# A change to a kernel

A Trainium2 kernel in raw Bass. Each change is traced through the code before it is run; then its result is given, and at the end why.

## The inputs

From the reference program:

~~~python
kernel_name = 'mk_flamingo_gated_d2_seqx_r4_f535c4'
~~~

The reference program's inputs, by name, type and shape:

~~~text
x: float32 [8, 512, 256]
ctx_1024: float32 [8, 1601, 256]
mask_BxSxS2_ff0: float32 [8, 512, 1601]
mask_1x1xSxS2_if1: int32 [1, 1, 512, 1601]
g_xattn: float32 [2]
g_ffn: float32 [2]
L0_xattn_W_q: float32 [256, 256]
L0_xattn_W_k: float32 [256, 256]
L0_xattn_W_v: float32 [256, 256]
L0_ffn_Wq: float32 [256, 1024]
L0_ffn_bq: float32 [1024]
L0_ffn_Wk: float32 [256, 1024]
L0_ffn_bk: float32 [1024]
L0_ffn_Wv: float32 [256, 1024]
L0_ffn_bv: float32 [1024]
L0_ffn_Wr: float32 [256, 16]
L0_ffn_br: float32 [16]
L0_ffn_Wo: float32 [256, 256]
L0_ffn_bo: float32 [256]
L1_xattn_w_q: float32 [256, 256]
L1_xattn_b_q: float32 [256]
L1_xattn_w_k: float32 [256, 256]
L1_xattn_b_k: float32 [256]
L1_xattn_w_v: float32 [256, 256]
L1_xattn_b_v: float32 [256]
L1_xattn_w_o: float32 [256, 256]
L1_xattn_b_o: float32 [256]
L1_ffn_w_gate: float32 [256, 8]
L1_ffn_b_gate: float32 [8]
L1_ffn_W1: float32 [8, 256, 1024]
L1_ffn_b1: float32 [8, 1024]
L1_ffn_W2: float32 [8, 1024, 256]
L1_ffn_b2: float32 [8, 256]
~~~

## The kernel

This version passes the check below. Parts that the changes do not touch are left out, as marked.

~~~python
from collections import namedtuple
from contextlib import ExitStack
import numpy as np
import concourse.bass as bass
from concourse import mybir
from concourse.bass import IndirectOffsetOnAxis
F32 = mybir.dt.float32
BF16 = mybir.dt.bfloat16
I32 = mybir.dt.int32
U32 = mybir.dt.uint32
ALU = mybir.AluOpType
ACT = mybir.ActivationFunctionType
AX = mybir.AxisListType
B, S, C, D = 8, 512, 1601, 256
P = 128
QT = S // P
KD = D // P
CT = -(-C // P)
# ... lines 19 to 42 left out
NT = TOK // P
# ... lines 44 to 47 left out
TE = NT - QT
# ... lines 49 to 52 left out
MB, F0, F1, F2, SB, VB = (0, 1), 2, 3, 4, (5, 6), 7
# ... lines 54 to 64 left out
U_SB = [79 + 5 * k + 3 * (k >= 4) for k in range(8)]
U_TB = [U_SB[i // 2] + 6 + 2 * (i % 2) for i in range(16)]
U_PVB, U_OB, U_LC = (U_SB[3] + 11, U_SB[7] + 11), (132, 133), 135
U_QG, U_XC, U_QC = (136, 138), (143, 146), (150, 152)
U_S = [141, 144, 147, 149] + [154 + 12 * t + d for t in range(3) for d in (0, 3, 6, 8)]
U_T = [U_S[4 * t + 3] + 4 + 2 * j for t in range(QT) for j in range(4)]
U_PV = [199 + 13 * c // 10 for c in range(2 * CT)]
N_LO = 6
Plan = namedtuple("Plan", "SC OA LB XB RL K V QB KB VB LA XA SB TB PVB OB LC QG XC QC S T PV wrap ctx")
LOOP = Plan(SC=12, OA=U_OA, LB=U_LB, XB=U_XB, RL=U_RL, K=U_K, V=U_V, QB=U_QB, KB=U_KB, VB=U_VB, LA=U_LA, XA=U_XA,
            SB=U_SB, TB=U_TB, PVB=U_PVB, OB=U_OB, LC=U_LC, QG=U_QG, XC=U_XC, QC=U_QC, S=U_S, T=U_T, PV=U_PV,
            wrap=NU, ctx=170)
O_SB = [111 + 3 * k + 3 * (k >= 4) for k in range(8)]
FIRST = Plan(SC=49, OA=(75, 77), LB=79, XB=(86, 88), RL=92, K=[78, 80, 94, 96, 98, 99, 100, 101],
             V=[79, 81, 82, 90, 93, 95, 97], QB=(104, 105), KB=(106, 107), VB=(108, 109), LA=0, XA=(7, 9),
             SB=O_SB, TB=[O_SB[i // 2] + 6 + 2 * (i % 2) for i in range(16)], PVB=(O_SB[3] + 11, O_SB[7] + 11),
             OB=(150, 151), LC=153, QG=(10, 12), XC=(161, 163), QC=(165, 167),
             S=[14, 15, 16, 17, 18, 19, 20, 21, 26, 27, 28, 29, 34, 35, 36, 37],
             T=[22, 23, 24, 25, 30, 31, 32, 33, 38, 39, 40, 41, 43, 44, 45, 46],
             PV=[48 + c for c in range(2 * CT)], wrap=0, ctx=0)
SECOND = FIRST._replace(LA=100, XA=(112, 115), QG=(153, 155),
                        S=[168, 170, 172, 174] + [178 + 10 * t + d for t in range(3) for d in (0, 2, 4, 6)],
                        T=[178 + 10 * t + 2 * j for t in range(QT) for j in range(4)],
                        PV=[216 + c for c in range(sum(u < NU for u in U_PV))], ctx=180)
# ... lines 89 to 109 left out
def m_ring(bb, g):
    if bb == 0 and g == 0:
        return MB + SB
    return MB_END if bb == B - 1 and g else MB
def s_bank(v):
    return SB[v % 2]
def ring_a(n, i):
    return (MB + (F0, F1))[i % 4] if n == 0 else (F0, F1)[i % 2]
def turn_a_bank(n, i):
    return (F2, SB[0])[i % 2] if n == 0 else F2
def k_bank(n, u):
    return (MB if n == 0 else (F0, F1))[u % 2]
def v_bank(n, i):
    return (SB if n == 0 else (F1, F0))[i % 2]
def kb_bank(n, m):
    return (MB if n == 0 else (F0, F1))[m]
def vb_bank(n, m):
    return (SB if n == 0 else (F0, F1))[m]
def ring_b(n, i):
    return ((F0, F1), MB)[i // 2 % 2][i % 2] if n == 0 else (F0, F1)[i % 2]
def turn_b_bank(n, i):
    return (F2, SB[0])[i % 2] if n == 0 else F2
def weigh_b_bank(n, p):
    return SB[1] if n == 0 and p == 0 else F2
# ... lines 134 to 139 left out
def norm_d(n):
    return 4 * n + 7 if n < B - 2 else 3 * B + n
# ... lines 142 to 144 left out
def flamingo(nc, a):
    ctx_stack = ExitStack()
    with ctx_stack:
# ... lines 148 to 151 left out
        PS = ctx_stack.enter_context(nc.psum_tensor("PS", [P, 8, 512], F32))
        ident = sb("ident", [P, P], F32)
        identb = sb("identb", [P, P], BF16)
# ... lines 155 to 220 left out
        R = 47536 - 1024 + 1088
        reg = sb("reg", [P, R], F32)
        regAB = reg[:, 0:R_AB]
        take = carve(regAB, R_AB)
        eA = [take([C], F32) for _ in range(2)]
# ... lines 226 to 229 left out
        ptB = [take([QT, S], F32) for _ in range(2)]
        pB = [take([S], F32) for _ in range(4)]
# ... lines 232 to 238 left out
        ks = [take([GH, C], BF16) for _ in range(2)]
        qs = [take([GH, S], BF16) for _ in range(3)]
        mraw = regC[:, 0:CT * S].bitcast(I32).rearrange("p (c q) -> p c q", c=CT)
        pr = [take([S], F32) for _ in range(RING)]
        at = 2 * GH * C // 2 + 3 * GH * S // 2
        eA0 = eA + [regC[:, at + i * C:at + (i + 1) * C] for i in range(2)]
        maskT = take([CT, S], BF16)
# ... lines 246 to 257 left out
        kr = [take([M_N + 1], F32) for _ in range(2)]
        kp = [take([3, M_N + 2], BF16) for _ in range(2)]
# ... lines 260 to 264 left out
        ohr = [take([NT, P], BF16) for _ in range(2)]
# ... lines 266 to 268 left out
        tot = take([TE, NE], F32)
        inc = [take([TE, NE], F32) for _ in range(2)]
        pick = take([NT, NE], F32)
        over = take([TE, NT - 1], F32)
        rk, rq, rr, pmr = (take([NT], F32) for _ in range(4))
# ... lines 274 to 278 left out
        tiles, tbase, tend, used = (take([NE], F32) for _ in range(4))
# ... lines 280 to 286 left out
        raw, here, head, stand, final, empty = (take([NJ], F32) for _ in range(6))
# ... lines 288 to 298 left out
        ys = [take([NH, D], F32) for _ in range(2)]
        w1 = [take([KD, FF], F32) for _ in range(WB)]
        w2 = [take([FM, D], F32) for _ in range(WB)]
        b1 = [take([FM], F32) for _ in range(WB)]
        b2 = [take([D], F32) for _ in range(WB)]
        xs = [take([NH, RW], F32) for _ in range(XB)]
        xsT = [take([KD, TS], F32) for _ in range(2)]
# ... lines 306 to 349 left out
        def _(sp):
# ... lines 351 to 368 left out
            def gather_heads(n):
                sp.wait_ge(v_idx, n + 1)
                sp.nop(nofuse=True)
                _, heads = nc.values_load_multi_w_load_instructions(
# ... lines 373 to 447 left out
            def fill(b, u):
                n, e = b + 1, b - 1
                if e >= 0:
# ... lines 451 to 454 left out
                    if u == 28:
                        sp.wait_ge(v_xn, 4 * norm_d(e) + 4)
# ... lines 457 to 527 left out
        def _(pool):
            pool.memset(ident[:], 0.0).then_inc(g_set, 1)
            pool.memset(identb[:], 0.0).then_inc(g_set, 1)
# ... lines 531 to 550 left out
            for m in (ident, identb):
# ... lines 552 to 555 left out
            def root(L):
                pool.wait_ge(v_var, L + 1)
# ... lines 558 to 566 left out
            def give_out(b, u):
                e = b - 1
                if u == 5:
                    pool.wait_ge(v_ao, NG * (e + 1))
                    pool.tensor_tensor(ao, ao, bvC[:].unsqueeze(1).broadcast_to([P, QT, D]), ALU.add).then_inc(g_ab, 1)
                if u == U_LD + 3:
                    root(norm_d(e))
            def keep_residual(b):
                pool.wait_ge(v_oB, QT * (b + 1))
                if b:
                    pool.wait_ge(x_stored, 16 * b)
                    pool.wait_ge(v_xn, 4 * norm_d(b - 1) + 4)
                pool.tensor_tensor(xc, xw, boC[:].unsqueeze(1).broadcast_to([P, QT, D]), ALU.add).then_inc(g_xc, 1)
            def prepare(n, u, p):
                if u == p.LB + 3:
                    root(norm_b(n))
                if u == p.XB[0] + 1:
                    pool.wait_ge(v_xn, 4 * norm_b(n) + 4)
                    pool.tensor_tensor(xw, xw, boB[:].unsqueeze(1).broadcast_to([P, QT, D]), ALU.add).then_inc(g_xb, 1)
# ... lines 586 to 681 left out
        def _(act):
# ... lines 683 to 685 left out
            def evac_xT(L, k):
                act.wait_ge(pe_xT, 2 * L + k + 1)
# ... lines 688 to 735 left out
            def give_out(b, u):
                e = b - 1
                for k in range(KD):
# ... lines 739 to 741 left out
                    if u == U_XD[k] + 1:
                        evac_xT(norm_d(e), k)
# ... lines 744 to 746 left out
            def prepare(n, u, p):
# ... lines 748 to 775 left out
                        high_k(n, i)
                for i in range(16):
                    if u == p.SB[i // 2] + 2 + i % 2:
                        exp_b(n, i)
                for i in range(16):
                    if u == p.TB[i] + 1:
                        evac_pb(n, i)
            def start_next(m, u, p):
                for k in range(KD):
                    if u == p.XA[k] + 1:
                        evac_xT(norm_a(m), k)
                    if u == p.QG[k] + 1:
                        evac_qg(m, k)
                for i in range(16):
                    if u == p.T[i] + 1:
                        evac_pa(m, i)
                for t in range(QT):
                    if u == p.S[4 * t + 3] + 2:
                        exp_a(m, t)
            def copy_rows(bb, g):
                act.wait_ge(pe_mT, NG * bb + g + 1)
                act.activation(mrow[:], PS[0:3 * GH, MB[0], 0:S // 2].bitcast(BF16), ACT.Copy).then_inc(a_mrow, 1)
            def evac_o(bb, g):
                act.wait_ge(pe_pv, UN * bb + CT * (g + 1))
                act.activation(oc, PS[:, VB, :], ACT.Copy).then_inc(a_oc, 1)
            def attend(b, u):
                n = b + 1
                g, v = u // UN, u % UN
                if v == MT[g]:
                    if g < NG - 1:
                        copy_rows(b, g + 1)
                    elif n < B:
                        copy_rows(n, 0)
                r = rows(v // GH)
                act.wait_ge(pe_st, NU * b + u + 1)
                past(act, pe_pv, UN * b + (u - RING) // GH + 1)
                act.activation(pr[u % RING][0:r, :], PS[0:r, s_bank(v), :], ACT.Exp).then_inc(a_expC, 1)
                if v == 2 and g:
                    evac_o(b, g - 1)
            for w in range(W_END):
                prepare(0, w, FIRST)
                start_next(0, w, FIRST)
                start_next(1, w, SECOND)
                if w == 42:
                    set_gains()
                if w == W_ROWS + 2:
                    copy_rows(0, 0)
            for b in range(B + 1):
                for u in range(NU):
                    if b < B:
                        attend(b, u)
                    if b >= 1 and u == 2:
                        evac_o(b - 1, NG - 1)
                    if b >= 1:
                        give_out(b, u)
                    if b + 1 < B:
                        prepare(b + 1, u, LOOP)
                    if b + 2 < B:
                        start_next(b + 2, u, LOOP)
            def hidden(j):
                par = j % WB
                act.wait_ge(w1_loaded[par], 32 * (j // WB + 1))
                for m in range(FM):
                    bank, at = h_place(j, m)
                    act.wait_ge(pe_h, HBK * j + m // (FM // HBK) + 1)
                    act.activation(hT[:, m, :], PS[:, bank, at:at + TS], ACT.Relu,
                                   bias=b1[par][:, m:m + 1]).then_inc(a_h, 1)
            for j in range(ET):
                hidden(j)
        @block.tensor
        def _(pe):
            mm, tr = nc.tensor.matmul, nc.tensor.transpose
            FB = (F0, F1)
            def nothing():
                pass
            pe.wait_ge(ld["a"], 16)
            for m in range(KD):
                for k in range(KD):
                    last = mm(PS[:, m, 0:D], qgA[:, k, m * P:(m + 1) * P], qgA[:, k, D:2 * D],
                              start=k == 0, stop=k == KD - 1)
# ... lines 856 to 862 stand in the diff
                    last = tr(PS[:, F2, t * P:(t + 1) * P], xn[:, t, k * P:(k + 1) * P], ident[:])
                last.then_inc(pe_xT, 1)
            def project_qg(n, LA, m, piece):
                pe.wait_ge(a_xT, 2 * LA + 2)
                past(pe, v_oB, QT * (n - 1) + 2 * m + 2 if n else 0)
                for k in range(KD):
                    last = mm(PS[:, FB[m], :], gA[:, k, m * P:(m + 1) * P], xT[:, k, :],
                              start=k == 0, stop=k == KD - 1)
                    if k == 0:
                        piece()
                last.then_inc(pe_qg, 1)
            def score_a(n, i, piece):
                t, (c0, w) = i // 4, A_CH[i % 4]
                if i < 2:
                    pe.wait_ge(a_qg, 2 * n + 2)
                    pe.wait_ge(ld["ctxT"], 16 * (n + 1))
                elif n:
                    pe.wait_ge(v_ttr, 16 * n + i - 1)
                else:
                    past(pe, v_ttr, i - 3)
                if n == 1 and i < 2:
                    pe.wait_ge(v_tq, i + 1)
                elif n and i in (4, 5):
                    pe.wait_ge(v_tq, 2 * n + i - 5)
                for k in range(KD):
                    last = mm(PS[:, ring_a(n, i), 0:w], qgA[:, k, t * P:(t + 1) * P], ctxT[:, k, c0:c0 + w],
                              start=k == 0, stop=k == KD - 1)
                    if k == 0:
                        piece()
                last.then_inc(pe_sA, 1)
            def turn_a(n, i):
                t, j = i // 4, i % 4
                if j == 0:
                    pe.wait_ge(a_expA, QT * n + t + 1)
                past(pe, a_ptA, 16 * n + i if n else i - 1)
                for c in range(4 * j, min(4 * j + 4, CT)):
                    last = tr(PS[0:rows(c), turn_a_bank(n, i), c % 4 * P:(c % 4 + 1) * P],
                              wA(n, t)[:, c * P:c * P + rows(c)], ident[:])
                last.then_inc(pe_ptA, 1)
            def weigh_a(n, i):
                m, c = i // CT, i % CT
                if i == 0:
                    pe.wait_ge(a_ptA, 16 * n + 16)
                    pe.wait_ge(ld["ctxN"], 32 * (n + 1))
                    pe.wait_ge(v_ttr, 16 * n + 16)
                r = rows(c)
                last = mm(PS[:, FB[m], :], ctxN[0:r, c, m * P:(m + 1) * P], ptA[0:r, c, :],
                          start=c == 0, stop=c == CT - 1)
                if c == CT - 1:
                    last.then_inc(pe_otA, 1)
            def out_a(n, j, piece):
                pe.wait_ge(a_otA, 2 * n + 2)
                if n == 0:
                    pe.wait_ge(ld["w"], 16 * NW)
                for t in (2 * j, 2 * j + 1):
                    for k in range(KD):
                        last = mm(PS[:, FB[j], t % 2 * D:(t % 2 + 1) * D], otA[:, k, t * P:(t + 1) * P], wvA[:, k, :],
                                  start=k == 0, stop=k == KD - 1)
                    if t == 2 * j:
                        piece()
                last.then_inc(pe_oA, 1)
            def project_k(n, u, piece):
                m, (c0, w) = u // NCH, M_CH[u % NCH]
                if n == 0:
                    pe.wait_ge(ld["k"], 16 * NK)
                    pe.wait_ge(v_ttr, 16)
                    past(pe, v_kr, u - 1)
                elif u == 0:
                    pe.wait_ge(v_oA, QT * n + 2)
                else:
                    pe.wait_ge(a_vp, VP * n + u)
                for k in range(KD):
                    last = mm(PS[:, k_bank(n, u), 0:w], wkC[:, k, m * P:(m + 1) * P], ctxT[:, k, c0:c0 + w],
                              start=k == 0, stop=k == KD - 1)
                    if k == 0:
                        piece()
                last.then_inc(pe_kp, 1)
            def route(n, LB):
                pe.wait_ge(v_ms, n + 1)
                pe.wait_ge(a_xT, 2 * LB + 2)
                for k in range(KD):
                    last = mm(PS[0:1, F2, 0:HB], msum[:, k:k + 1], wrB[:, k, :], start=k == 0, stop=k == KD - 1)
                last.then_inc(pe_rl, 1)
            def project_b(n, m, which, piece):
                if which == 0:
# ... lines 948 to 953 left out
                    for k in range(KD):
                        last = mm(PS[:, FB[m], :], ws[:, 0, k, 2 * m:2 * m + 2, :], xT[:, k, :],
                                  start=k == 0, stop=k == KD - 1)
                    last.then_inc(pe_qB, 1)
                elif which == 1:
                    if n == 0:
                        pe.wait_ge(v_kr, 7 + m)
                    else:
                        pe.wait_ge(v_qB, 2 * n + m + 1)
                    for k in range(KD):
                        last = mm(PS[:, kb_bank(n, m), :], ws[:, 1, k, 2 * m:2 * m + 2, :], xT[:, k, :],
                                  start=k == 0, stop=k == KD - 1)
                    last.then_inc(pe_kB, 1)
                else:
                    if n == 0:
                        pe.wait_ge(a_vp, VP)
                    else:
                        pe.wait_ge(a_kB, 2 * n + m + 1)
                    for t in (2 * m, 2 * m + 1):
                        for k in range(KD):
                            last = mm(PS[:, vb_bank(n, m), t % 2 * D:(t % 2 + 1) * D], xT[:, k, t * P:(t + 1) * P],
                                      ws[:, 2, k, :, :], start=k == 0, stop=k == KD - 1)
                    last.then_inc(pe_vB, 1)
            def score_b(n, k):
                p, t = k // QT, k % QT
                if n == 0 and k < 2:
                    pe.wait_ge(v_qB, 2)
                    pe.wait_ge(a_kB, 2)
                elif n == 0:
                    pe.wait_ge(a_expB, 2 * k - 2)
                elif k == 0:
                    pe.wait_ge(a_vB, 2 * n + 2)
                else:
                    pe.wait_ge(a_expB, 16 * n + 2 * k)
                for h in range(2):
                    mm(PS[:, ring_b(n, 2 * k + h), :], qB[DB * h:DB * (h + 1), p, t * P:(t + 1) * P], kB[DB * h:DB * (h + 1), p, :],
                       start=True, stop=True).then_inc(pe_sB, 1)
            def turn_b(n, i):
                pe.wait_ge(v_pB, 16 * n + i + 1)
                if n == 0 and i < 2:
                    pe.wait_ge(a_vB, 2)
                    pe.wait_ge(a_xT, 2 * norm_a(1) + 2)
                elif n == 0:
                    pe.wait_ge(a_ptB, i - 1)
                elif i == 8:
                    pe.wait_ge(v_otB, 2 * n + 1)
                elif i:
                    pe.wait_ge(a_ptB, 16 * n + i)
                for k in range(QT):
                    last = tr(PS[:, turn_b_bank(n, i), k * P:(k + 1) * P], pB[i % 4][:, k * P:(k + 1) * P], ident[:])
                last.then_inc(pe_tB, 1)
            def weigh_b(n, p, half):
                if half == 0:
                    pe.wait_ge(a_ptB, 16 * n + 8 * (p + 1))
                for k in (2 * half, 2 * half + 1):
                    for h in range(2):
                        last = mm(PS[DB * h:DB * (h + 1), weigh_b_bank(n, p), :], vB[:, k, (2 * p + h) * DB:(2 * p + h + 1) * DB],
                                  ptB[h][:, k, :], start=k == 0, stop=k == QT - 1)
                if half:
                    last.then_inc(pe_pvB, 1)
            def out_b(n, j, piece):
                pe.wait_ge(v_otB, 2 * n + 2)
                for t in (2 * j, 2 * j + 1):
                    for k in range(KD):
                        last = mm(PS[:, FB[j], t % 2 * D:(t % 2 + 1) * D], oB[:, k, t * P:(t + 1) * P], woB[:, k, :],
                                  start=k == 0, stop=k == KD - 1)
                    if t == 2 * j:
                        piece()
                last.then_inc(pe_oB, 1)
            def project_q(n, LC, m, piece):
                pe.wait_ge(a_xT, 2 * LC + 2)
                if n == 0:
                    pe.wait_ge(a_qg, 4)
                elif n + 1 < B:
                    pe.wait_ge(v_ttr, 16 * n + m + 19)
                else:
                    pe.wait_ge(v_oB, QT * n + 2 * m + 2)
                for k in range(KD):
                    last = mm(PS[:, FB[m], :], wqC[:, k, m * P:(m + 1) * P], xT[:, k, :],
                              start=k == 0, stop=k == KD - 1)
                    if k == 0:
# ... lines 1035 to 1040 stand in the diff
                        pe.wait_ge(a_ptA, 16 * (e + 3))
                    elif e == B - 2:
                        pe.wait_ge(a_xT, 2 * norm_c(B - 1) + 2)
                    else:
                        pe.wait_ge(v_lg, B - 1)
                else:
                    pe.wait_ge(a_aT, 2 * e + 1)
                for t in range(QT):
# ... lines 1049 to 1054 stand in the diff
                    pe.wait_ge(v_oC, QT * e + 2)
                for t in (2 * j, 2 * j + 1):
                    for k in range(KD):
                        last = mm(PS[:, F2, t % 2 * D:(t % 2 + 1) * D], aoT[:, k, t * P:(t + 1) * P], woC[:, k, :],
                                  start=k == 0, stop=k == KD - 1)
                    if t == 2 * j:
# ... lines 1061 to 1066 stand in the diff
                        last = mm(PS[:, F2, t * NE:(t + 1) * NE], xT[:, k, t * P:(t + 1) * P], wgD[:, k, :],
                                  start=k == 0, stop=k == KD - 1)
                last.then_inc(pe_gate, 1)
            def project_v(n, i, piece):
                if n == 0:
                    pe.wait_ge(ld["k"], 16 * NK)
                    pe.wait_ge(a_ptA, 16)
                    past(pe, a_vp, i - 1)
                elif i == 0:
                    pe.wait_ge(v_oA, QT * n + 4)
                else:
                    pe.wait_ge(v_kr, 8 * n + i)
                for c in range(2 * i, min(2 * i + 2, CT)):
                    for k in range(KD):
                        last = mm(PS[0:rows(c), v_bank(n, i), c % 2 * D:(c % 2 + 1) * D],
                                  ctxT[:, k, c * P:c * P + rows(c)], wvC[:, k, :],
                                  start=k == 0, stop=k == KD - 1)
                    if c == 2 * i:
                        piece()
                last.then_inc(pe_vp, 1)
            def give_out(b, u, piece=nothing):
                e = b - 1
                for k in range(KD):
                    if u == U_O1[k]:
                        turn_o(e, k)
                        piece()
                    if u == U_O2[k]:
                        out_c(e, k, piece)
                        piece()
                    if u == U_XD[k]:
                        turn_x(norm_d(e), k)
                        piece()
                if u == U_GATE:
                    gate(norm_d(e))
                    piece()
            def prepare(n, u, p, piece=nothing):
                if p.wrap and u + p.wrap in p.PV:
                    weigh_a(n, p.PV.index(u + p.wrap))
                    piece()
                if u in p.V:
                    project_v(n, p.V.index(u), piece)
                    piece()
                if u in p.K:
                    project_k(n, p.K.index(u), piece)
                    piece()
                for k in range(KD):
                    if u == p.OA[k]:
                        out_a(n, k, piece)
                        piece()
                    if u == p.XB[k]:
                        if k == 0 and n >= 2:
                            pe.wait_ge(v_lg, n - 1)
                        turn_x(norm_b(n), k)
                        piece()
                    if u == p.QB[k]:
                        project_b(n, k, 0, piece)
                        piece()
                    if u == p.KB[k]:
                        project_b(n, k, 1, piece)
                        piece()
                    if u == p.VB[k]:
                        project_b(n, k, 2, piece)
                        piece()
                    if u in (p.PVB[k], p.PVB[k] + 1):
                        weigh_b(n, k, u - p.PVB[k])
                        piece()
                    if u == p.OB[k]:
                        out_b(n, k, piece)
                        piece()
                    if u == p.XC[k]:
                        pe.wait_ge(v_otB, 2 * n + 2)
                        turn_x(norm_c(n), k)
                        piece()
                    if u == p.QC[k]:
                        project_q(n, norm_c(n), k, piece)
                        piece()
                if u == p.RL:
                    route(n, norm_b(n))
                    piece()
                for k in range(8):
                    if u == p.SB[k]:
# ... lines 1148 to 1172 left out
            def scores_c(bb, g, i, with_mask):
# ... lines 1174 to 1184 left out
                last = mm(PS[:, bank, 0:w], qs[(NG * bb + g) % 3][0:ROWS, h, t * P:(t + 1) * P],
                          ks[g % 2][0:ROWS, h, c0:c0 + w], start=True, stop=True)
                if with_mask:
                    for c in range(c0 // P, -(-(c0 + w) // P)):
                        lo, hi = max(c0 - c * P, 0), min(c0 + w - c * P, rows(c))
                        last = mm(PS[:, bank, c * P + lo - c0:c * P + hi - c0],
                                  maskT[0:rows(c), c, t * P:(t + 1) * P], identb[0:rows(c), lo:hi],
                                  start=False, stop=True, skip_group_check=True)
                last.then_inc(pe_sC, 1)
            def transpose_m(bb, g):
                pe.wait_ge(v_np, NG * bb + g + 1)
                for t in range(QT):
                    last = tr(PS[0:3 * GH, MB[0], t * P // 2:(t + 1) * P // 2].bitcast(BF16),
                              npt[:, t, :, :].rearrange("p r h -> p (r h)"), identb[:])
                last.then_inc(pe_mT, 1)
            def scores_t(b, g, v, with_mask):
# ... lines 1201 to 1207 left out
                last = mm(PS[0:r, bank, :], ks[g % 2][0:STK, h, c * P:c * P + r], qs[(NG * b + g) % 3][0:STK, h, :],
                          start=True, stop=not with_mask)
                if with_mask:
                    last = mm(PS[0:r, bank, :], identb[0:r, 0:r], maskT[0:r, c, :], start=False, stop=True)
                last.then_inc(pe_st, 1)
            def values_c(bb, g, c):
# ... lines 1214 to 1216 left out
                    pe.wait_ge(vc_lo, 16 * (bb + 1))
                if g == 0 and c == N_LO:
                    pe.wait_ge(vc_hi, 16 * (bb + 1))
                pe.wait_ge(a_expC, NU * bb + UN * g + GH * (c + 1))
                r = rows(c)
                for h in range(GH):
                    last = mm(PS[32 * h:32 * h + DC + 1, VB, :], vc[0:r, c, g * GH + h, :],
                              pr[(UN * g + GH * c + h) % RING][0:r, :], start=c == 0, stop=c == CT - 1)
                last.then_inc(pe_pv, 1)
            def transpose_o(bb, g):
                pe.wait_ge(a_oc, NG * bb + g + 1)
                for t in range(QT):
                    last = tr(PS[:, VB, t * P:(t + 1) * P], oc[:, t * P:(t + 1) * P], ident[:])
                last.then_inc(pe_oT, 1)
            def ahead_of(b, u):
                g, v = u // UN, u % UN
                if g < NG - 1:
                    return (b, g + 1, chunks(g, v)) if 0 <= b < B else (b, g + 1, ())
                return (b + 1, 0, chunks(g, v)) if 0 <= b + 1 < B else (b + 1, 0, ())
            def step(b, u, with_mask):
                g, v = u // UN, u % UN
                nb, ng, ahead = ahead_of(b, u)
                if v == MT[g] and 0 <= nb < B:
                    transpose_m(nb, ng)
                if 0 <= b < B:
                    scores_t(b, g, v, with_mask)
                todo = iter(ahead)
                def piece():
                    for i in todo:
                        scores_c(nb, ng, i, with_mask)
                        break
                piece()
                if 0 <= b < B:
                    if v == 2 and g:
                        values_c(b, g - 1, CT - 1)
                    if v == 4 and g:
                        transpose_o(b, g - 1)
                    if v >= 7 and v % GH == GH - 1:
                        values_c(b, g, v // GH - 1)
                        piece()
                if b >= 1 and u == 2:
                    values_c(b - 1, NG - 1, CT - 1)
                if b >= 1 and u == 4:
                    transpose_o(b - 1, NG - 1)
                if b >= 1:
                    give_out(b, u, piece)
                if 0 <= b + 1 < B:
                    prepare(b + 1, u, LOOP, piece)
                if b + 2 < B:
                    start_next(b + 2, u, LOOP, piece)
                if b == B - 1 and u == 163:
                    pe.wait_ge(v_oh, 1)
                    ohf = oh[:, 0:TE, :].rearrange("p t e -> p (t e)")
                    mm(PS[:, F2, 0:TE * NE], lt, ohf, start=True, stop=True).then_inc(pe_rank, 1)
                    mm(PS[:, F2, TE * NE:2 * TE * NE], onesD, ohf, start=True, stop=True).then_inc(pe_rank, 1)
                for i in todo:
                    scores_c(nb, ng, i, with_mask)
            def open_step(w, with_mask=False):
                prepare(0, w, FIRST)
                start_next(0, w, FIRST)
                start_next(1, w, SECOND)
                if W_PIECE[0] <= w < W_PIECE[1]:
                    for i in (2 * (w - W_PIECE[0]), 2 * (w - W_PIECE[0]) + 1):
                        scores_c(0, 0, i, with_mask)
                if w == W_ROWS:
                    transpose_m(0, 0)
            def attend(with_mask):
                for w in range(W_PIECE[0], W_END):
                    open_step(w, with_mask)
                for b in range(B):
                    for u in range(NU):
                        step(b, u, with_mask)
            for w in range(W_PIECE[0]):
                open_step(w)
            pe.wait_ge(v_mf, 1)
            masked = pe.value_load(mflag[0:1, 0:1], min_val=0, max_val=1)
            pe.wait_ge(ld["ones"], 32)
            with pe.If(masked != 0):
                attend(True)
            with pe.Else():
# ... lines 1297 to 1302 stand in the diff
                    last = mm(PS[:, 0, t * NE:(t + 1) * NE], lt if i == t else onesD, oh[:, TE + i, :],
                              start=i == 0, stop=i == t)
# ... lines 1305 to 1311 stand in the diff
                    pe.wait_ge(v_oht, 5)
                for k in range(2):
                    last = mm(PS[:, 1, 0:NJ], ohr[k][:, i, :], oht[:, i, :], start=i == 0 and k == 0,
                              stop=i == NT - 1 and k == 1)
            last.then_inc(pe_id, 1)
            pe.wait_ge(v_raw, 1)
            mm(PS[:, 2, 0:NJ], row0, raw, start=True, stop=True).then_inc(pe_head, 1)
            def turn_rows(j):
                pe.wait_ge(xs_loaded[j % XB], 16 * NH * (j // XB + 1))
                if j >= 2:
                    pe.wait_ge(v_xsT, j - 1)
                for kk in range(KD):
                    for t in range(NH):
                        last = tr(PS[:, j % 2, kk * TS + t * P:kk * TS + (t + 1) * P],
                                  xs[j % XB][:, t, kk * P:(kk + 1) * P], ident[:])
                last.then_inc(pe_xsT, 1)
            def hidden(j):
                pe.wait_ge(w1_loaded[j % WB], 32 * (j // WB + 1))
                pe.wait_ge(v_xsT, j + 1)
                for m in range(FM):
                    bank, at = h_place(j, m)
                    for kk in range(KD):
                        last = mm(PS[:, bank, at:at + TS], w1[j % WB][:, kk, m * P:(m + 1) * P], xsT[j % 2][:, kk, :],
                                  start=kk == 0, stop=kk == KD - 1)
                    if (m + 1) % (FM // HBK) == 0:
                        last.then_inc(pe_h, 1)
            def outputs(j):
                pe.wait_ge(w2_loaded[j % WB], 32 * (j // WB + 1))
                for t in range(NH):
                    past(pe, v_y, NH * j + t - 1)
                    for m in range(FM):
                        if t == 0:
                            pe.wait_ge(a_h, FM * j + m + 1)
# ... lines 1345 to 1350 stand in the diff
                if j + 1 < ET:
                    turn_rows(j + 1)
                outputs(j)
        @block.vector
        def _(dve):
            own = Ticks(v_self)
            v = nc.vector
            v.memset(PS[:, VB, :], 0.0).then_inc(v_set, 1)
            v.memset(small[:], 0.0).then_inc(v_set, 1)
            def set_mask():
                dve.wait_ge(ld["mT"], 32)
                v.tensor_scalar(maskT[:, 0:CT - 1, :], mraw[:, 0:CT - 1, :], 0.0, MASKED,
                                ALU.is_equal, ALU.mult).then_inc(*own.tick())
                v.tensor_scalar(maskT[0:CL, CT - 1, :], mraw[0:CL, CT - 1, :], 0.0, MASKED,
                                ALU.is_equal, ALU.mult).then_inc(*own.tick())
                dve.wait_ge(v_self, own.now())
                v.tensor_reduce(small[:, 20:21], maskT[:, 0:CT - 1, :], AX.XY, ALU.min,
                                negate=True).then_inc(*own.tick())
                v.tensor_reduce(small[0:CL, 21:22], maskT[0:CL, CT - 1, :], AX.X, ALU.min,
                                negate=True).then_inc(*own.tick())
                dve.wait_ge(v_self, own.now())
                v.tensor_tensor(small[:, 20:21], small[:, 20:21], small[:, 21:22], ALU.max).then_inc(v_mT, 2)
            def set_flag():
                dve.wait_ge(g_set, 7)
                v.tensor_scalar(mflag[:, 0:1], small[:, 32:33], 0.0, None, ALU.is_gt).then_inc(v_mf, 1)
            def set_gains():
                dve.wait_ge(a_set, 1)
                v.tensor_scalar(boB[:], boB[:], tg[:, 2:3], None, ALU.mult).then_inc(v_set, 1)
                v.tensor_scalar(boC[:], boC[:], tg[:, 1:2], None, ALU.mult).then_inc(v_set, 1)
            def ln_stats(src, ts):
                for t in ts:
                    v.bn_stats(st[:, t, :], src[:, t, :]).then_inc(*own.tick())
            def ln_aggr():
                dve.wait_ge(v_self, own.now())
                dve.nop(nofuse=True)
                for t in range(QT):
                    v.bn_aggr(mv[:, t, :], st[:, t, :]).then_inc(*own.tick())
                dve.wait_ge(v_self, own.now())
                v.tensor_scalar(vpe[:], mv[:, :, 1], EPS, None, ALU.add).then_inc(v_var, 1)
            def ln_norm(L, src, ts):
                dve.wait_ge(g_rstd, L + 1)
                for t in ts:
                    v.tensor_scalar(xn[:, t, :], src[:, t, :], mv[:, t, 0:1], rstd[:, t:t + 1],
                                    ALU.subtract, ALU.mult).then_inc(v_xn, 1)
            def add_mask(n, i):
                t, (c0, w) = i // 4, A_CH[i % 4]
                if i % 4 == 0 and n == 0:
                    dve.wait_ge(ld[f"mk{t}"], 16)
                elif i % 4 == 0:
                    dve.wait_ge(ld[f"mk{t % 2}"], 16 * (2 * n + t // 2))
                if i % 4 == 0:
                    past(dve, v_nmA, QT * n + t)
                dve.wait_ge(pe_sA, 16 * n + i + 1)
                dve.nop(nofuse=True)
                v.tensor_tensor_reduce(out=wA(n, t)[:, c0:c0 + w], in0=PS[:, ring_a(n, i), 0:w],
                                       in1=wA(n, t)[:, c0:c0 + w], scale=1.0, scalar=-3.0e38,
                                       op0=ALU.add, op1=ALU.max,
                                       accum_out=mxA[:, i % 4:i % 4 + 1]).then_inc(v_ttr, 1)
                if i % 4 == 3:
                    dve.wait_ge(v_ttr, 16 * n + i + 1)
                    v.tensor_reduce(nmA[:, t:t + 1], mxA, AX.X, ALU.max, negate=True).then_inc(v_nmA, 1)
            def scale_a(n):
                dve.wait_ge(a_expA, QT * n + QT)
                v.reciprocal(rcA, rsA).then_inc(v_rcA, 1)
                dve.wait_ge(v_rcA, 2 * n + 1)
                v.tensor_scalar(rcA, rcA, tg[:, 0:1], None, ALU.mult).then_inc(v_rcA, 1)
            def residual_a(n, j):
                dve.wait_ge(v_rcA, 2 * n + 2)
                past(dve, g_xc, n)
                dve.wait_ge(pe_oA, 2 * n + j + 1)
                for t in (2 * j, 2 * j + 1):
                    v.scalar_tensor_tensor(out=xw[:, t, :], in0=PS[:, (F0, F1)[j], t % 2 * D:(t % 2 + 1) * D],
                                           scalar=rcA[:, t:t + 1], in1=xin[:, t, :], op0=ALU.mult,
                                           op1=ALU.add).then_inc(v_oA, 1)
            lrow, drow, erow, prow = (rt[0:1, i, :] for i in (0, 1, 2, 4))
            def route_1(n):
                dve.wait_ge(pe_rl, n + 1)
                v.scalar_tensor_tensor(out=lrow, in0=PS[0:1, F2, 0:HB], scalar=1.0 / S, in1=brB[:],
                                       op0=ALU.mult, op1=ALU.add).then_inc(*own.tick())
                dve.wait_ge(v_self, own.now())
# ... lines 1431 to 1487 left out
            def gate_1(e):
                dve.wait_ge(pe_gate, e + 1)
                v.tensor_tensor(lg[:], PS[:, F2, 0:QT * NE].rearrange("p (t e) -> p t e", t=QT),
                                bgD[:].unsqueeze(1).broadcast_to([P, QT, NE]), ALU.add).then_inc(v_lg, 1)
# ... lines 1492 to 1496 left out
                v.tensor_tensor(lgd[:], lg[:], mx8[:, :, 0:1].broadcast_to([P, QT, NE]),
# ... lines 1498 to 1502 left out
            def gate_2(e):
# ... lines 1504 to 1509 left out
                v.tensor_scalar(w16[:], rw[:].unsqueeze(2).broadcast_to([P, QT, 16]), tg[:, 3:4], None,
                                ALU.mult).then_inc(v_wt, 1)
            def give_out(b, u, piece):
# ... lines 1513 to 1528 left out
                if w in (6, 7):
                    ln_norm(norm_d(e), xc, (2 * w - 12, 2 * w - 11))
# ... lines 1531 to 1537 left out
            def prepare(n, u, p, piece):
# ... lines 1539 to 1596 left out
                for i in range(16):
                    if u == p.SB[i // 2] + 1 + i % 2:
                        max_b(n, i)
                        piece()
                    if u == p.SB[i // 2] + 4 + i % 2:
# ... lines 1602 to 1650 left out
            def heads_out(bb, g):
# ... lines 1652 to 1655 left out
                for t in range(QT):
                    ins = v.tensor_tensor(
                        ao[:, t, g * GH * DC:(g + 1) * GH * DC].rearrange("p (h d) -> p h d", h=GH),
                        src[:, t, :, 0:DC], rcC[:, t, :].unsqueeze(2).broadcast_to([P, GH, DC]), ALU.mult)
# ... lines 1660 to 1668 left out
            def mark(t0, t1):
                n = t1 - t0
                v.tensor_tensor(oh[:, t0:t1, :], expert[:, t0:t1].unsqueeze(2).broadcast_to([P, n, NE]),
                                iota_e.unsqueeze(1).broadcast_to([P, n, NE]), ALU.is_equal).then_inc(v_oh, 1)
            def split_rank(t0, t1, rank):
# ... lines 1674 to 1676 left out
                alone(v.tensor_tensor(over[:, 0:n, :], rk[:, t0:t1].unsqueeze(2).broadcast_to([P, n, NT - 1]),
                                      iota_q.unsqueeze(1).broadcast_to([P, n, NT - 1]), ALU.is_ge))
# ... lines 1679 to 1687 left out
            def mark_early():
                dve.wait_ge(g_late, 15)
                dve.wait_ge(v_self, own.now())
                mark(0, TE)
            def rank_early():
                dve.wait_ge(pe_rank, 2)
                alone(v.tensor_copy(tot, PS[:, F2, TE * NE:2 * TE * NE].rearrange("p (t e) -> p t e", t=TE)))
                src, step_, n_pass = tot, 1, 0
                while step_ < TE:
                    dst = inc[n_pass % 2]
                    v.tensor_copy(dst[:, 0:step_, :], src[:, 0:step_, :]).then_inc(*own.tick())
                    alone(v.tensor_tensor(dst[:, step_:, :], src[:, step_:, :], src[:, :TE - step_, :], ALU.add))
                    src, step_, n_pass = dst, 2 * step_, n_pass + 1
                v.tensor_copy(base, src[:, TE - 1, :]).then_inc(*own.tick())
                alone(v.tensor_tensor(tot, src, tot, ALU.subtract))
                alone(v.tensor_tensor(tot, tot, PS[:, F2, 0:TE * NE].rearrange("p (t e) -> p t e", t=TE), ALU.add))
                split_rank(0, TE, tot)
# ... lines 1705 to 1751 left out
            mark(TE, NT)
            dve.wait_ge(pe_rank, 3)
            dve.wait_ge(v_ohr, 2 * TE)
            alone(v.tensor_tensor(ncount, base, PS[:, 0, QT * NE:(QT + 1) * NE], ALU.add))
            alone(v.tensor_tensor(cmp, ncount.unsqueeze(2).broadcast_to([P, NE, TOK // TS]),
                                  iota_k.unsqueeze(1).broadcast_to([P, NE, TOK // TS]), ALU.is_gt))
            alone(v.tensor_reduce(tiles, cmp, AX.X, ALU.add))
            alone(v.tensor_tensor(cmpb, tiles.unsqueeze(1).broadcast_to([P, NE, NE]), below, ALU.mult))
            alone(v.tensor_reduce(tbase, cmpb, AX.X, ALU.add))
            alone(v.tensor_tensor(tend, tbase, tiles, ALU.add))
            alone(v.tensor_tensor(tcmp, tend.unsqueeze(1).broadcast_to([P, ET, NE]),
                                  iota_t.unsqueeze(2).broadcast_to([P, ET, NE]), ALU.is_le))
# ... lines 1764 to 1768 left out
            def columns(t0, t1, pieces):
                n = t1 - t0
                alone(v.tensor_tensor(pick[:, t0:t1, :], oh[:, t0:t1, :],
                                      tbase.unsqueeze(1).broadcast_to([P, n, NE]), ALU.mult))
# ... lines 1773 to 1775 left out
                for i in range(t0, t1, k):
                    v.tensor_tensor(oht[:, i:i + k, :], tj[:, i:i + k].unsqueeze(2).broadcast_to([P, k, NJ]),
                                    iota_j.unsqueeze(1).broadcast_to([P, k, NJ]), ALU.is_equal).then_inc(v_oht, 1)
            dve.wait_ge(v_self, own.now())
            columns(0, TE, 4)
            v.tensor_scalar(empty, iota_j, tend[:, NE - 1:NE], None, ALU.is_ge).then_inc(*own.tick())
            v.tensor_scalar(final, iota_j, tend[:, NE - 1:NE], -1.0, ALU.subtract, ALU.is_equal).then_inc(*own.tick())
            late = pick[:, TE:NT, :]
            alone(v.tensor_tensor(late, PS[:, 0, 0:QT * NE].rearrange("p (t e) -> p t e", t=QT),
                                  base.unsqueeze(1).broadcast_to([P, QT, NE]), ALU.add))
            split_rank(TE, NT, late)
            dve.wait_ge(v_ohr, 2 * NT)
            columns(TE, NT, 1)
# ... lines 1789 to 1866 left out
~~~

## The check

Each version is built for the chip and then run in the instruction-level simulator with its race detector on. The run must end, and the outputs must be finite and agree with the reference within bounds. A version can fail by a data race, a semaphore race, a deadlock, NaN or inf, wrong values, a read of memory that it has not written, or a refusal by the build. The simulator fills memory that was never written with NaN and refuses most reads of bytes that still belong to an earlier tile. The race detector takes semaphore waits and drains, with what follows from them, as order. Queue order serves between TensorE's matmuls and transposes, except in the row-tile case below; on another engine it does not order a compute instruction's write after an earlier compute instruction's read, whatever the distance. It also counts as data races, when nothing orders them, two engines on one PSUM bank and 32-partition quadrant, reads included; two matmuls from different row tiles of one tiling mode into one bank and quadrant; and two Pool instructions in which different Q7 cores both read or both write the same 16 partitions, the cores being counted from each operand's start partition. A wait on an engine's compute instruction covers its earlier compute instructions. Most reads of SBUF or PSUM bytes last written under another tensor's name are refused, padding included.

## Change 1, to the kernel above

~~~diff
--- before.py
+++ after.py
@@ -856,7 +856,12 @@
                 last.then_inc(pe_set, 1)
             pe.wait_ge(g_set, 6)
             pe.wait_ge(v_set, 3)
+            def warm(n):
+                for _ in range(n):
+                    mm(PS[:, SB[0], :].rearrange("p (t q) -> p t q", t=QT), identb[:], identb[:].unsqueeze(1).broadcast_to([P, QT, P]), start=True, stop=True)
             def turn_x(L, k):
+                if L == norm_d(B - 1):
+                    warm((18, 2)[k])
                 pe.wait_ge(v_xn, 4 * L + 4)
                 past(pe, a_xT, 2 * L + k)
                 for t in range(QT):
@@ -1035,6 +1040,8 @@
                         piece()
                 last.then_inc(pe_qC, 1)
             def turn_o(e, k):
+                if e == B - 1:
+                    warm((11, 2)[k])
                 if k == 0:
                     pe.wait_ge(g_ab, e + 1)
                     if e < B - 2:
@@ -1049,6 +1056,8 @@
                     last = tr(PS[:, F2, t * P:(t + 1) * P], ao[:, t, k * P:(k + 1) * P], ident[:])
                 last.then_inc(pe_aT, 1)
             def out_c(e, j, piece):
+                if e == B - 1:
+                    warm((2, 3)[j])
                 if j == 0:
                     pe.wait_ge(a_aT, 2 * e + 2)
                 else:
@@ -1061,6 +1070,8 @@
                         piece()
                 last.then_inc(pe_oC, 1)
             def gate(LD):
+                if LD == norm_d(B - 1):
+                    warm(2)
                 pe.wait_ge(a_xT, 2 * LD + 2)
                 for t in range(QT):
                     for k in range(KD):
@@ -1297,6 +1308,7 @@
                 attend(False)
             for u in range(NU):
                 step(B, u, False)
+            warm(7)
             for t in range(QT):
                 pe.wait_ge(v_oh, 2)
                 for i in range(t + 1):
@@ -1305,7 +1317,10 @@
             for i in range(QT):
                 last = mm(PS[:, 0, QT * NE:(QT + 1) * NE], onesD, oh[:, TE + i, :], start=i == 0, stop=i == QT - 1)
             last.then_inc(pe_rank, 1)
+            warm(16)
             for i in range(NT):
+                if i == TE:
+                    warm(12)
                 if i % 7 == 0 and i < TE:
                     pe.wait_ge(v_oht, i // 7 + 1)
                 if i == TE:
@@ -1345,6 +1360,7 @@
                         last = mm(PS[:, 6 + (NH * j + t) % 2, 0:D], hT[:, m, t * P:(t + 1) * P], w2[j % WB][:, m, :],
                                   start=m == 0, stop=m == FM - 1)
                     last.then_inc(pe_y, 1)
+            warm(28)
             turn_rows(0)
             for j in range(ET):
                 hidden(j)
~~~

### Trace

1. The hunks in order.
- Hunk 1 defines `warm(n)`: n matmuls into `PS[:, SB[0], :]` (bank 5, all 128 partitions, 512 fp32), stationary `identb[:]`, moving `identb` broadcast to [128, 4, 128]. There is no semaphore. `turn_x` gains 18 or 2 of them when `L == norm_d(B - 1)`.
- Hunk 2: `turn_o` gains 11 or 2 when `e == B - 1`.
- Hunk 3: `out_c` gains 2 or 3.
- Hunk 4: `gate` gains 2.
- Hunk 5: 7 before the rank matmuls.
- Hunk 6: 16 before the `pe_id` loop and 12 inside it at `i == TE`.
- Hunk 7: 28 before `turn_rows(0)`.

2. Operand legality. `SB` is (5, 6) from `MB, F0, F1, F2, SB, VB = (0, 1), 2, 3, 4, (5, 6), 7`. The output slice [128, 512] rearranged with t=4 gives [128, 4, 128]: 2048 bytes per partition, exactly one bank and contiguous. The moving operand is [128, 4, 128], so 512 columns, the stated maximum. Its middle dim has step 0, which is an element step of a read along the partition; dim 0 still steps one row. The stationary operand is 128 x 128 bf16, contraction 128 on both sides. The result is fp32 in PSUM. Both inputs are bf16. Nothing is illegal in what is printed.

3. Names. `mm` is assigned at the head of the tensor block, and `warm` is defined in the same function before `turn_x`. `QT`, `P`, `B` and `norm_d` are module names. The calls after `pe.Else()` lie in that same function, so the name resolves.

4. Which calls hit the conditions? `norm_d(7)`: 7 < 6 is false, so 3*8+7 = 31. `norm_d(6)` = 30 and `norm_d(5)` = 27. With four norms per batch and eight batches the numbers run 0 to 31, so 31 should belong to one norm; the other formulas are left out. `norm_d` is passed only in `give_out`, with e = b-1, and e = 7 means b = 8 = B, the extra pass `step(B, u, False)`. `turn_o` and `out_c` with e = B-1 come from that pass too.

5. Who writes `identb` before the first `warm`? Pool memsets it and fills it in `for m in (ident, identb)`. PE holds `pe.wait_ge(g_set, 6)` early, and in `turn_o` of earlier e it holds `pe.wait_ge(g_ab, e + 1)`, on a Pool instruction issued long after the fill. A wait on an engine's compute instruction covers its earlier compute instructions, so the read at e = 7 follows the fill. `identb` is its own `sb` tensor, not a piece of `reg`, so the tail's carving does not rename its bytes.

6. Main question: can a `warm` write meet ScalarE still reading bank 5? The reader is `act.activation(pr[u % RING][0:r, :], PS[0:r, s_bank(v), :], ACT.Exp).then_inc(a_expC, 1)`, with bank 5 for even v. The PSUM page of the Trainium skill says that two engines on one bank and quadrant raise a collision, so a real wait is required. In `step(8, 2)`, PE runs `values_c(b - 1, NG - 1, CT - 1)`, that is `values_c(7, NG-1, CT-1)`, whose wait is `pe.wait_ge(a_expC, NU * bb + UN * g + GH * (c + 1))`. With UN = GH*CT (c is v // GH over CT chunks) and NU = NG*UN, this is 7*NU + (NG-1)*UN + UN = 8*NU. `attend` increments once per u for b = 0 to 7, so 8*NU means every exp is finished.

7. Does the first `warm` come after that wait? The first call is `turn_o(7, 0)` at `U_O1[0]`, a constant left out, and `warm(11)` precedes its `g_ab` wait. In `step`, `values_c` at u = 2 and `transpose_o` at u = 4 stand before `give_out`. `turn_o` needs `g_ab` = 8, which Pool gives only after `pool.wait_ge(v_ao, NG * (e + 1))`, all groups of batch 7. The last group's output comes through `values_c` at u = 2 and `transpose_o` at u = 4 on this same queue. Had `U_O1[0]` been below 2, the passing kernel's PE would have waited for work behind itself. So every `warm` is issued after the 8*NU wait, and the exp reads are ordered ahead of it.

8. Other earlier users of bank 5: `turn_a_bank(0, i)`, `turn_b_bank(0, i)`, `v_bank(0, i)` and `m_ring(0, 0)`, all for batch 0. Their readers must have finished before `scores_t` of batch 0 rewrites the bank, and the exp waits behind those scores are 8*NU deep by now. `MB_END` is left out. Its scores for batch 7 feed `v_np`, `mrow` and then the scores whose exps step 6 waited for, so those chains have also closed.

9. Does anything in the extra pass or tail put live data in bank 5 for another engine? In `step(8, u)`, `scores_t` is guarded by `0 <= b < B`, `ahead_of` returns an empty tuple, and `prepare` and `start_next` are guarded out. What remains writes VB (7) and F2 (4). The rank matmuls write bank 0, the `pe_id` group bank 1, the head matmul bank 2, `turn_rows` banks 0 and 1, outputs 6 and 7. DVE reads `PS[:, F2, ...]` and `PS[:, 0, ...]`. No printed value of that stretch lives in bank 5.

10. `h_place` is left out and may name bank 5 for `hidden`. The last `warm(28)` is issued before `turn_rows(0)`, hence before every `hidden`. TensorE against TensorE is ordered by the queue; the tensor engine page states that matmuls start and complete in program order. Each hidden group opens with `start=kk == 0`, which overwrites, so identity sums cannot leak in. ScalarE reads only after `pe_h`.

11. Row tiles. `warm` contracts over all 128 rows from partition 0. Earlier bank-5 scores read `ks[g % 2][0:STK, ...]`, perhaps a smaller row tile, but they are separated by the exp wait. Later hidden matmuls use 128 rows. There is no pair from different row tiles of one mode without a wait.

12. Open accumulation groups. `warm(12)` at `i == TE` sits inside the bank 1 group (`start=i == 0 and k == 0`). `start=True` on bank 5 clears bits only over bank 5's 2 KiB, so the bank 1 sum is untouched. The other calls stand before a group's first matmul: in `turn_o`, `out_c`, `gate` and `turn_x` they precede the waits. `warm(16)` follows the last rank matmul, and `last.then_inc(pe_rank, 1)` has already been attached to that matmul.

13. Semaphores and progress. No `last` variable is reassigned by `warm`, since it discards its result, so every `then_inc` still lands on the intended matmul. No count changes, and no `warm` waits. About 103 extra matmuls only delay PE; no cycle of waits appears.

14. Weighing. The riskiest access is the first `warm(11)` write to bank 5 against the last exp reads. It closes through `pe.wait_ge(a_expC, NU * bb + UN * g + GH * (c + 1))` at 8*NU in `step(B, 2)`. Nothing reads the identity products. What remains is the hidden `h_place` and the builder's view of the broadcast moving operand, neither of which shows a fault in print. The forecast is a pass with unchanged outputs.

Verdict before the run: it passes the check (chance of passing: 94 in 100).

### Result

The version passed the check. It also gave the right result on a Trainium2 chip.

## Why change 1 passed

A near version failed with a data race:

~~~text
RaceCondition: Single-core race (core 0)
WRITE(reg) without proper synchronization with prior op READ(reg) which is PE instruction #8483, but this WRITE is only synchronized with PE instructions through #8467. The current op is SDMA packets on HWDGE queue of SP (qSPDynamicHW) engines 0,1,2,3,4,5,6,7,8,9,10,11,12,13,14,15 (#728 on engine 0).
Prior Instruction I-48414 :  PE Matmult out=[dt.float32@PS_set+2560:[[4096, 128], [1, 512]]] in=[dt.bfloat16@reg_set+48908:[[95200, 128], [1, 512]], dt.bfloat16@identb_set:[[128, 128], [1, 128]]] start_tensor_calc=True stop_tensor_calc=True tile_size=(128, 128) tile_position=(0, 0) 
[cut]
~~~

From that version to this one:

~~~diff
--- before.py
+++ after.py
@@ -859,5 +859,5 @@
             def warm(n):
                 for _ in range(n):
-                    mm(PS[:, SB[0], :], identb[:], maskT[:, 0, :], start=True, stop=True)
+                    mm(PS[:, SB[0], :].rearrange("p (t q) -> p t q", t=QT), identb[:], identb[:].unsqueeze(1).broadcast_to([P, QT, P]), start=True, stop=True)
             def turn_x(L, k):
                 if L == norm_d(B - 1):
~~~

The easiest place to break was the moving operand. `warm` has no `then_inc`, so nothing can wait on its reads directly; only a later signalled TensorE instruction covers them. Here both inputs are `identb`, its own tensor from `sb("identb", [P, P], BF16)`, and no printed line writes it after Pool's set-up. No later write therefore has to wait for these reads.

The near version differs in that operand and in the view of the output, which covers the same bytes of bank 5: it reads `maskT[:, 0, :]`, which `take` carves from `reg`, the block that the tail reuses (`ys`, `w1`, `xs` are also carved). Its message names matmul #8483, with output at `PS_set+2560` (5 × 512, bank 5), input from `reg_set` and stationary `identb_set`. An SP DMA write to `reg` was ordered with PE only through #8467, 16 instructions earlier. Likely this is the end of `warm(16)`, after the matmul that carries `pe_rank`; the message does not name the call. The rule comes from the message: a write must be ordered after the earlier read.

In PSUM, bank 5 is safe because `pe.wait_ge(a_expC, NU * bb + UN * g + GH * (c + 1))` in `values_c(b - 1, NG - 1, CT - 1)` precedes every `warm`.

The trace in hindsight. The forecast was right. Steps 5 to 7 decided it: `identb` lies outside `reg`, and the `a_expC` wait clears bank 5. Step 5 used the separate tensor against renamed bytes and did not ask which later writes must wait for the unsignalled reads; that is the near version's fault. Step 8's list of the earlier users of bank 5 is incomplete: it omits `vb_bank(0, 0)`, which is also `SB[0]`, but the step's argument covers that batch 0 use as well. The sum of 103 recounts: 18+2+11+2+2+3+2+7+16+12+28. Steps 6, 8 and 10 lean on left-out lines (the values of `UN` and `NU`, `MB_END`, `h_place`). The pass settles these doubts for the checker, and the correct chip run agrees with it.

To carry over. When matmuls without a semaphore are added as filler, check not only who wrote their inputs but who writes those bytes later and what that writer waits for. An operand that is never rewritten avoids the question, whereas one carved from reused storage does not.
